# A change to a kernel

A Trainium2 kernel in raw Bass. Each change is traced through the code before it is run; then its result is given, and at the end why.

## The inputs

From the reference program:

~~~python
kernel_name = 'mk_flamingo_gated_d1_seqx_r4_7a1491'
~~~

The reference program's inputs, by name, type and shape:

~~~text
x: float32 [16, 112, 256]
ctx_1024: float32 [16, 375, 256]
mask_Bx1xSxS2_if1: int32 [16, 1, 112, 375]
g_xattn: float32 [1]
g_ffn: float32 [1]
L0_xattn_Wq: float32 [256, 256]
L0_xattn_bq: float32 [256]
L0_xattn_Wo: float32 [256, 256]
L0_xattn_bo: float32 [256]
L0_ffn_rhs: float32 [256, 256]
~~~

## The kernel

This version passes the check below.

~~~python
from contextlib import ExitStack
import concourse.bass as bass
from concourse import mybir
F32 = mybir.dt.float32
BF16 = mybir.dt.bfloat16
I32 = mybir.dt.int32
ALU = mybir.AluOpType
ACT = mybir.ActivationFunctionType
AX_X = mybir.AxisListType.X
MASKED = -(2.0 ** 100)
ROUND = 1.5 * 2.0 ** 23
INT8_MAX = 127.0
LN_EPS = 1e-5
AMAX_FLOOR = 1e-12
LOWEST = -3.0e38
HI, MID, LO = 0, 1, 2
Q_PARTS = (HI, HI, HI, MID, MID, LO)
K_PARTS = (HI, MID, LO, HI, MID, HI)
def flamingo_gated_block(nc, x, ctx_t, mask, g_xattn, g_ffn, wq_t, bq, wo_t, bo, rhs_t, out):
    NB, S, D = x.shape
    KEYS = mask.shape[2]
    P = 128
    DC = D // P
    H = 16
    DK = D // H
    HH = H // 2
    KPAD = 384
    KC = KPAD // P
    CHUNK = [min(P, KEYS - c * P) for c in range(KC)]
    G = 4
    NG = H // G
    UNITS = NG * KC
    TERMS = DK * len(Q_PARTS)
    STACK = TERMS + 3
    VW = DK + 1
    NR, NT, NJ, NP_ = 3, 2, 2, 4
    MB = 4
    assert NB % MB == 0 and NB % 2 == 0
    with ExitStack() as stack_:
        def sb(name, shape, dt=F32):
            return stack_.enter_context(nc.sbuf_tensor(name, shape, dt))
        def bank(name):
            return stack_.enter_context(nc.psum_tensor(name, [P, 512], F32))
        def sem(name):
            return stack_.enter_context(nc.semaphore(name))
        ident = sb("ident", [P, P])
        ident_bf = sb("ident_bf", [P, P], BF16)
        ones = sb("ones", [P, P])
        ones_bf = sb("ones_bf", [P, 2 * H * 2 * KPAD // P], BF16)
        wq_sb = sb("wq_sb", [P, DC, D])
        wo_sb = sb("wo_sb", [P, DC, D])
        bq_sb = sb("bq_sb", [P, DC])
        bq_scaled = sb("bq_scaled", [P, DC])
        bo_row = sb("bo_row", [S, D])
        gates = sb("gates", [S, 2])
        tanh_g = sb("tanh_g", [S, 2])
        rhs_sb = sb("rhs_sb", [P, DC, D])
        rhs_amax = sb("rhs_amax", [P, DC])
        rhs_scale = sb("rhs_scale", [P, DC])
        rhs_inv = sb("rhs_inv", [P, DC])
        rhs_round = sb("rhs_round", [P, DC, D])
        rhs_qt = sb("rhs_qt", [P, DC, D], BF16)
        rhs_q = sb("rhs_q", [P, DC, D], BF16)
        scale_diag = sb("scale_diag", [P, DC, P])
        scale_row = sb("scale_row", [S, D])
        minus_half = sb("minus_half", [S, 1])
        minus_one = sb("minus_one", [S, 1])
        x_sb = sb("x_sb", [S, 2, 2, D])
        x_bo = sb("x_bo", [S, 6, D])
        ctx_sb = sb("ctx_sb", [P, 2, DC, KEYS])
        mask_sb = sb("mask_sb", [S, NB, KEYS], I32)
        penalty = sb("penalty", [S, NB, KPAD], BF16)
        masked_any = sb("masked_any", [S, NB])
        masked_row = sb("masked_row", [S, 1])
        masked_min = sb("masked_min", [1, 1])
        masked_flag = sb("masked_flag", [1, 1], I32)
        stats1 = sb("stats1", [S, 6])
        mv1 = sb("mv1", [S, 2])
        var1 = sb("var1", [S, 1])
        rstd1 = sb("rstd1", [S, 1])
        y_sb = sb("y_sb", [S, D])
        y_t = sb("y_t", [P, DC, S])
        q32 = sb("q32", [P, DC, S])
        q_rest = sb("q_rest", [P, DC, S])
        q_part = sb("q_part", [P, 2, 3, DC, 2, S], BF16)
        k32 = sb("k32", [P, 2, DC, KEYS])
        k_rest = sb("k_rest", [P, DC, KEYS])
        k_part = sb("k_part", [P, 2, 3, DC, 2, KPAD], BF16)
        q_stack = sb("q_stack", [P, 2, H, 2, S], BF16)
        k_stack = sb("k_stack", [P, 2, H, 2, KPAD], BF16)
        v_ones = sb("v_ones", [P, 4, KC, H, VW])
        masked_scores = sb("masked_scores", [S, NR, KEYS], BF16)
        row_max = sb("row_max", [S, 2, H])
        minus_max = sb("minus_max", [S, HH])
        m_rest = sb("m_rest", [S, HH])
        m_part = sb("m_part", [S, 2, 3, HH], BF16)
        m_t = sb("m_t", [3 * HH, 2, S], BF16)
        p_t = sb("p_t", [P, NP_, G * S])
        o_t = sb("o_t", [P, NG * S])
        inv_sum = sb("inv_sum", [S, H])
        attn = sb("attn", [S, D])
        attn_t = sb("attn_t", [P, DC, S])
        x1 = sb("x1", [S, 2, D])
        stats2 = sb("stats2", [S, 6])
        mv2 = sb("mv2", [S, 2])
        var2 = sb("var2", [S, 1])
        rstd2 = sb("rstd2", [S, 1])
        centred = sb("centred", [S, D])
        amax = sb("amax", [S, 1])
        amax_n = sb("amax_n", [S, 1])
        row_scale = sb("row_scale", [S, 2])
        inv_scale = sb("inv_scale", [S, 1])
        to_int = sb("to_int", [S, 1])
        q_low = sb("q_low", [S, D])
        q_round = sb("q_round", [S, D])
        q_int = sb("q_int", [S, D], BF16)
        q_int_t = sb("q_int_t", [P, DC, S], BF16)
        ffn = sb("ffn", [S, D])
        final = sb("final", [S, 2, 2, D])
        rows_ps = [bank(f"rows_ps{i}") for i in range(NR)]
        st_ps = [bank(f"st_ps{i}") for i in range(NT)]
        o_ps = bank("o_ps")
        job_ps = [bank(f"job_ps{i}") for i in range(NJ)]
        s_wq = sem("wq_loaded")
        s_weights = sem("weights_loaded")
        s_gates = sem("gates_loaded")
        s_ident = sem("ident_ready")
        s_const = sem("constants_ready")
        s_ones = sem("ones_rows_landed")
        s_bias = sem("scaled_bias_ready")
        s_tanh = sem("tanh_ready")
        s_bo = sem("gated_bo_ready")
        s_rhs = sem("rhs_quantised")
        s_rhs_t = sem("rhs_transposed")
        s_diag = sem("scale_diag_ready")
        s_scale = sem("scale_broadcast")
        s_setup = sem("setup_banks_read")
        s_x = [sem(f"x_loaded{i}") for i in range(2)]
        s_ctx = [sem(f"ctx_loaded{i}") for i in range(2)]
        s_mask = [sem(f"mask_loaded{i}") for i in range(NB // MB)]
        s_kst = [[sem(f"k_stack_landed{a}{i}") for i in range(2)] for a in range(DC)]
        s_qst = [[sem(f"q_stack_landed{a}{i}") for i in range(2)] for a in range(DC)]
        s_mrow = [[sem(f"max_rows_landed{a}{i}") for i in range(2)] for a in range(DC)]
        s_any = sem("masked_any_ready")
        s_any_t = sem("masked_any_transposed")
        s_flag = sem("masked_flag_ready")
        s_out = [sem(f"out_stored{i}") for i in range(2)]
        s_stats1 = sem("stats1_ready")
        s_rstd1 = sem("rstd1_ready")
        s_y = sem("y_ready")
        s_xbo = sem("x_plus_bo_ready")
        s_pen = sem("penalty_ready")
        s_khi, s_krest, s_kmid, s_klo = (sem(f"k_{n}_ready") for n in ("hi", "rest", "mid", "lo"))
        s_qhi, s_qrest, s_qmid, s_qlo = (sem(f"q_{n}_ready") for n in ("hi", "rest", "mid", "lo"))
        s_rows = sem("row_scores_ready")
        s_max = sem("row_max_ready")
        s_mpart = sem("max_parts_ready")
        s_st = sem("scores_t_ready")
        s_p = sem("p_ready")
        s_pv = sem("pv_done")
        s_o = sem("o_t_copied")
        s_stats2 = sem("stats2_ready")
        s_rstd2 = sem("rstd2_ready")
        s_amax = sem("amax_ready")
        s_toint = sem("to_int_ready")
        s_qround = sem("q_rounded")
        s_qint = sem("q_int_ready")
        s_ffn = sem("ffn_ready")
        s_final = sem("final_ready")
        s_dve = sem("vector_step")
        s_act = sem("scalar_step")
        s_pool = sem("gpsimd_step")
        JOBS = {
            0: [("k0", 4)], 1: [("xt", 4)], 2: [("m1", 0), ("ot", -1)], 3: [("qp", 4)], 4: [("nt", -1)],
            5: [("q8", -2)], 6: [("k1", 4), ("ff", -2)], 7: [("wo", -1)], 8: [("m0", 1)],
            9: [("v0", 3)], 10: [("v1", 3)], 11: [("v2", 3)],
        }
        PERIODS = range(-5, NB + 2)
        MASK_UNITS = ((-4, 5), (-4, 9), (-3, 5), (-3, 9))
        WEIGHT_UNIT, FLAG_UNIT = 2, 8
        ROW_HEADS = (1, 2, 1, 2, 1, 1, 1, 2, 1, 2, 1, 1)
        KINDS = [k for u in range(UNITS) for k, _ in JOBS[u]]
        s_job = {k: sem(f"job_{k}_ready") for k in KINDS}
        s_read = {k: sem(f"job_{k}_read") for k in KINDS}
        order = [(k, t + lag) for t in PERIODS for u in range(UNITS) for k, lag in JOBS[u]
                 if 0 <= t + lag < NB]
        job_at = {job: i for i, job in enumerate(order)}
        def job_bank(kind, b):
            return job_ps[job_at[(kind, b)] % NJ]
        def has(b):
            return 0 <= b < NB
        def heads_in(u):
            return range(sum(ROW_HEADS[:u]), sum(ROW_HEADS[:u + 1]))
        def stacked(eng, landed, j, blocks):
            for a in range(DC):
                eng.wait_ge(landed[a][j % 2], 16 * blocks * (j // 2 + 1))
        block = stack_.enter_context(nc.Block())
        @block.sync
        def _(sp):
            def load_x(j):
                if j >= 2:
                    sp.wait_ge(s_y, 2 * (j - 1))
                    sp.wait_ge(s_xbo, 2 * (j - 1))
                sp.dma_start(x_sb[:, j % 2, :, :], x[2 * j:2 * j + 2].rearrange("b s d -> s b d")
                             ).then_inc(s_x[j % 2], 16)
            def load_ctx(b):
                if b >= 2:
                    sp.wait_ge(s_job["k1"], b - 1)
                sp.dma_start(ctx_sb[:, b % 2, :, :], ctx_t[b]).then_inc(s_ctx[b % 2], 16)
            def load_masks(i):
                sp.dma_start(mask_sb[:, MB * i:MB * (i + 1), :], mask[MB * i:MB * (i + 1)].rearrange("b s k -> s b k")
                             ).then_inc(s_mask[i], 16)
            def fill_stack(j, a, parts, src, dst, landed, ready, which):
                for part in which:
                    sp.wait_ge(ready[part], 2 * j + 2)
                    for i in [i for i, p in enumerate(parts) if p == part]:
                        sp.dma_start(
                            dst[DK * i:DK * (i + 1), j % 2, HH * a:HH * (a + 1), :, :
                                ].rearrange("d h b n -> d (h b n)"),
                            src[:, j % 2, part, a, :, :].rearrange("p b n -> p (b n)")
                        ).then_inc(landed[a][j % 2], 16)
            def fill_k(j, a, which=(HI, MID, LO)):
                fill_stack(j, a, K_PARTS, k_part, k_stack, s_kst, (s_khi, s_kmid, s_klo), which)
            def fill_q(j, a, which=(HI, MID, LO)):
                fill_stack(j, a, Q_PARTS, q_part, q_stack, s_qst, (s_qhi, s_qmid, s_qlo), which)
            def max_rows(b, a):
                sp.wait_ge(s_read[f"m{a}"], b + 1)
                if b >= 4:
                    sp.wait_ge(s_st, UNITS * (b - 3))
                sp.dma_start(q_stack[TERMS:STACK, b // 2 % 2, HH * a:HH * (a + 1), b % 2, :],
                             m_t[:, a, :]).then_inc(s_mrow[a][b % 2], 16)
            sp.dma_start(wq_sb[:], wq_t).then_inc(s_wq, 16)
            load_ctx(0)
            sp.dma_start(bq_sb[:], bq).then_inc(s_wq, 16)
            load_x(0)
            load_ctx(1)
            sp.dma_start(gates[:, 0:1], g_xattn.partition_broadcast(S)).then_inc(s_gates, 16)
            sp.dma_start(gates[:, 1:2], g_ffn.partition_broadcast(S)).then_inc(s_gates, 16)
            sp.dma_start(bo_row[:], bo.partition_broadcast(S)).then_inc(s_gates, 16)
            for i in range(NB // MB):
                load_masks(i)
            load_x(1)
            for dst, src in ((wo_sb, wo_t), (rhs_sb, rhs_t)):
                sp.dma_start(dst[:], src).then_inc(s_weights, 16)
            for t in PERIODS:
                if t % 2 == 0 and 2 <= (t + 6) // 2 < NB // 2:
                    load_x((t + 6) // 2)
                filling = t % 2 == 0 and has(t + 2)
                j = (t + 2) // 2
                if filling:
                    if j == 0:
                        sp.wait_ge(s_const, 3)
                        for i in range(TERMS, STACK):
                            sp.dma_start(k_stack[i:i + 1, :, :, :, :].rearrange("p j h b n -> p (j h b n)"),
                                         ones_bf[:, :]).then_inc(s_ones, 16)
                    if j >= 2:
                        sp.wait_ge(s_st, 2 * UNITS * (j - 1))
                    if j == 0:
                        fill_q(j, 0)
                    fill_k(j, 0, (HI, MID))
                if t % 2 == 1 and has(t + 1):
                    fill_q((t + 1) // 2, 1, (MID, LO))
                if has(t):
                    max_rows(t, 1)
                if 2 <= t + 5 < NB:
                    load_ctx(t + 5)
                if filling:
                    fill_k(j, 0, (LO,))
                    if j > 0:
                        fill_q(j, 0)
                    fill_k(j, 1, (HI,))
                if has(t + 1):
                    max_rows(t + 1, 0)
                if filling:
                    fill_k(j, 1, (MID, LO))
                    fill_q(j, 1, (HI,))
                b = t - 2
                if b == NB - 2:
                    sp.wait_ge(s_final, b + 1)
                    sp.dma_start(out[b], final[:, b // 2 % 2, 0, :]).then_inc(s_out[b // 2 % 2], 16)
                elif b == NB - 1:
                    sp.wait_ge(s_final, b + 1)
                    sp.dma_start(out[b], final[:, b // 2 % 2, 1, :]).then_inc(s_out[b // 2 % 2], 16)
                elif has(b) and b % 2 == 1:
                    sp.wait_ge(s_final, b + 1)
                    sp.dma_start(out[b - 1:b + 1].rearrange("b s d -> s b d"), final[:, b // 2 % 2, :, :]
                                 ).then_inc(s_out[b // 2 % 2], 16)
            stores = [16 * len(range(i, NB // 2, 2)) for i in range(2)]
            stores[(NB // 2 - 1) % 2] += 16
            for i in range(2):
                sp.wait_ge(s_out[i], stores[i])
        @block.tensor
        def _(pe):
            def bank_free(kind, b):
                i = job_at[(kind, b)]
                if i >= NJ:
                    k, bb = order[i - NJ]
                    pe.wait_ge(s_read[k], bb + 1)
            def mm(out_, lhs_t, rhs, start=True, stop=True):
                return nc.tensor.matmul(out_, lhs_t, rhs, start=start, stop=stop, skip_group_check=True)
            def k_projection(b, a):
                pe.wait_ge(s_ctx[b % 2], 16 * (b // 2 + 1))
                for c in range(DC):
                    ins = mm(job_bank(f"k{a}", b)[:, 0:KEYS], wq_sb[:, c, a * P:(a + 1) * P],
                             ctx_sb[:, b % 2, c, :], c == 0, c == DC - 1)
                return ins
            def v_transpose(b, c):
                pe.wait_ge(s_read["k1"], b + 1)
                for a in range(DC):
                    ins = nc.tensor.transpose(job_bank(f"v{c}", b)[0:CHUNK[c], a * P:(a + 1) * P],
                                              k32[:, b % 2, a, c * P:c * P + CHUNK[c]], ident[:, :])
                return ins
            def y_transpose(b):
                pe.wait_ge(s_y, b + 1)
                for c in range(DC):
                    ins = nc.tensor.transpose(job_bank("xt", b)[:, c * S:(c + 1) * S],
                                              y_sb[:, c * P:(c + 1) * P], ident[0:S, 0:S])
                return ins
            def q_projection(b):
                pe.wait_ge(s_read["xt"], b + 1)
                for a in range(DC):
                    for c in range(DC):
                        ins = mm(job_bank("qp", b)[:, a * S:(a + 1) * S], wq_sb[:, c, a * P:(a + 1) * P],
                                 y_t[:, c, :], c == 0, c == DC - 1)
                return ins
            def max_transpose(b, a):
                pe.wait_ge(s_mpart, 2 * b + a + 1)
                return nc.tensor.transpose(job_bank(f"m{a}", b)[0:3 * HH, 0:S // 2].bitcast(BF16),
                                           m_part[:, a, :, :].rearrange("q n h -> q (n h)"),
                                           ident_bf[0:S, 0:S])
            def o_transpose(b):
                pe.wait_ge(s_o, b + 1)
                for g in range(NG):
                    ins = nc.tensor.transpose(job_bank("ot", b)[0:S, g * P:(g + 1) * P],
                                              o_t[:, g * S:(g + 1) * S], ident[:, :])
                return ins
            def attn_transpose(b):
                pe.wait_ge(s_read["ot"], b + 1)
                for c in range(DC):
                    ins = nc.tensor.transpose(job_bank("nt", b)[:, c * S:(c + 1) * S],
                                              attn[:, c * P:(c + 1) * P], ident[0:S, 0:S])
                return ins
            def out_projection(b):
                pe.wait_ge(s_read["nt"], b + 1)
                for c in range(DC):
                    ins = mm(job_bank("wo", b)[0:S, 0:D], attn_t[:, c, :], wo_sb[:, c, :], c == 0, c == DC - 1)
                return ins
            def q_int_transpose(b):
                pe.wait_ge(s_qint, b + 1)
                for c in range(DC):
                    ins = nc.tensor.transpose(
                        job_bank("q8", b)[:, c * S // 2:(c + 1) * S // 2].bitcast(BF16),
                        q_int[:, c * P:(c + 1) * P], ident_bf[0:S, 0:S])
                return ins
            def ffn_product(b):
                pe.wait_ge(s_read["q8"], b + 1)
                for c in range(DC):
                    ins = mm(job_bank("ff", b)[0:S, 0:D], q_int_t[:, c, :], rhs_q[:, c, :], c == 0, c == DC - 1)
                return ins
            run = {
                "k0": lambda b: k_projection(b, 0), "k1": lambda b: k_projection(b, 1),
                "v0": lambda b: v_transpose(b, 0), "v1": lambda b: v_transpose(b, 1),
                "v2": lambda b: v_transpose(b, 2), "xt": y_transpose, "qp": q_projection,
                "m0": lambda b: max_transpose(b, 0), "m1": lambda b: max_transpose(b, 1),
                "ot": o_transpose, "nt": attn_transpose, "wo": out_projection,
                "q8": q_int_transpose, "ff": ffn_product,
            }
            def row_scores(b, h):
                j = b // 2
                if b % 2 == 0 and h % HH == 0:
                    pe.wait_ge(s_kst[h // HH][j % 2], 16 * len(K_PARTS) * (j // 2 + 1))
                    pe.wait_ge(s_qst[h // HH][j % 2], 16 * len(Q_PARTS) * (j // 2 + 1))
                r = H * b + h
                if r >= NR:
                    pe.wait_ge(s_max, r - NR + 1)
                mm(rows_ps[r % NR][0:S, 0:KEYS], q_stack[0:TERMS, j % 2, h, b % 2, :],
                   k_stack[0:TERMS, j % 2, h, b % 2, 0:KEYS]).then_inc(s_rows, 1)
            def scores_t(n, masked):
                b, g, c = n // UNITS, n % UNITS // KC, n % KC
                if c == 0 and g % 2 == 0:
                    pe.wait_ge(s_mrow[g // 2][b % 2], 16 * (b // 2 + 1))
                if n >= NT:
                    pe.wait_ge(s_p, n - NT + 1)
                tile = st_ps[n % NT]
                if masked:
                    mm(tile[:, 0:G * S].rearrange("k (j q) -> k j q", j=G), penalty[:, b, c * P:(c + 1) * P],
                       ident_bf[0:S, 0:S].unsqueeze(1).to_broadcast([S, G, S]), True, False)
                for j in range(G):
                    ins = mm(tile[:, j * S:(j + 1) * S],
                             k_stack[0:STACK, b // 2 % 2, G * g + j, b % 2, c * P:(c + 1) * P],
                             q_stack[0:STACK, b // 2 % 2, G * g + j, b % 2, :], not masked, not masked or j == G - 1)
                ins.then_inc(s_st, 1)
            def pv(n):
                b, g, c = n // UNITS, n % UNITS // KC, n % KC
                if n % UNITS == 0:
                    pe.wait_ge(s_read["v2"], b + 1)
                    if b >= 1:
                        pe.wait_ge(s_o, b)
                pe.wait_ge(s_p, n + 1)
                for j in range(G):
                    ins = mm(o_ps[32 * j:32 * j + VW, g * S:(g + 1) * S],
                             v_ones[0:CHUNK[c], b % 4, c, G * g + j, :],
                             p_t[0:CHUNK[c], n % NP_, j * S:(j + 1) * S], c == 0, c == KC - 1)
                ins.then_inc(s_pv, 1)
            def ffn_weight():
                pe.wait_ge(s_rhs, 1)
                for c in range(DC):
                    for a in range(DC):
                        ins = nc.tensor.transpose(
                            st_ps[0][:, (c * D + a * P) // 2:(c * D + (a + 1) * P) // 2].bitcast(BF16),
                            rhs_qt[:, a, c * P:(c + 1) * P], ident_bf[:, :])
                ins.then_inc(s_rhs_t, 1)
                pe.wait_ge(s_diag, 1)
                for a in range(DC):
                    ins = mm(st_ps[1][0:S, a * P:(a + 1) * P], ones[:, 0:S], scale_diag[:, a, :])
                ins.then_inc(s_scale, 1)
                pe.wait_ge(s_setup, 2)
            def mask_flag():
                pe.wait_ge(s_any, 1)
                nc.tensor.transpose(st_ps[0][0:1, 0:S], masked_row[:, :], ident[0:S, 0:S]).then_inc(s_any_t, 1)
                pe.wait_ge(s_flag, 1)
                return pe.value_load(masked_flag[0:1, 0:1], min_val=0, max_val=1)
            def period(t, units, masked):
                for u in units:
                    n = UNITS * t + u
                    if has(t + 1):
                        for h in heads_in(u):
                            row_scores(t + 1, h)
                    if 0 <= n + 1 < UNITS * NB:
                        scores_t(n + 1, masked)
                    for kind, lag in JOBS[u]:
                        if has(t + lag):
                            bank_free(kind, t + lag)
                            run[kind](t + lag).then_inc(s_job[kind], 1)
                    if 0 <= n - 1 < UNITS * NB:
                        pv(n - 1)
            pe.wait_ge(s_wq, 32)
            pe.wait_ge(s_ident, 2)
            pe.wait_ge(s_const, 3)
            for t in PERIODS:
                units = range(UNITS)
                if t == -1:
                    period(t, range(FLAG_UNIT), False)
                    ffn_weight()
                    pe.wait_ge(s_ones, 48)
                    any_masked = mask_flag()
                    units = range(FLAG_UNIT, UNITS)
                if -1 <= t < NB:
                    with pe.If(any_masked):
                        period(t, units, True)
                    with pe.Else():
                        period(t, units, False)
                else:
                    period(t, units, False)
        @block.scalar
        def _(act):
            step = [0]
            def settle(ins):
                step[0] += 1
                ins.then_inc(s_act, 1)
                act.wait_ge(s_act, step[0])
            def exp(n):
                b, c = n // UNITS, n % KC
                act.wait_ge(s_st, n + 1)
                if n >= NP_:
                    act.wait_ge(s_pv, n - NP_ + 1)
                nc.scalar.activation(p_t[0:CHUNK[c], n % NP_, :], st_ps[n % NT][0:CHUNK[c], 0:G * S],
                                     ACT.Exp).then_inc(s_p, 1)
            def k_copy(b, a):
                act.wait_ge(s_job[f"k{a}"], b + 1)
                if a == 0 and b >= 2:
                    act.wait_ge(s_job["v2"], b - 1)
                    act.wait_ge(s_krest, b - 1)
                nc.scalar.activation(k32[:, b % 2, a, :], job_bank(f"k{a}", b)[:, 0:KEYS], ACT.Identity,
                                     bias=bq_sb[:, a:a + 1]).then_inc(s_read[f"k{a}"], 1)
            def k_high(b):
                if b >= 4:
                    stacked(act, s_kst, b // 2 - 2, len(K_PARTS))
                act.wait_ge(s_read["k0"], b + 1)
                act.wait_ge(s_read["k1"], b + 1)
                nc.scalar.copy(k_part[:, b // 2 % 2, HI, :, b % 2, 0:KEYS], k32[:, b % 2, :, :]).then_inc(s_khi, 1)
            def v_copy(b, c):
                act.wait_ge(s_job[f"v{c}"], b + 1)
                if c == 0 and b >= 4:
                    act.wait_ge(s_pv, UNITS * (b - 3))
                n = CHUNK[c]
                nc.scalar.copy(
                    v_ones[0:n, b % 4, c, :, 0:DK].rearrange("k (a h) d -> k a h d", a=DC),
                    job_bank(f"v{c}", b)[0:n, 0:D].rearrange("k (a d h) -> k a h d", a=DC, d=DK),
                ).then_inc(s_read[f"v{c}"], 1)
            def y_copy(b):
                act.wait_ge(s_job["xt"], b + 1)
                if b >= 1:
                    act.wait_ge(s_job["qp"], b)
                nc.scalar.copy(y_t[:, :, :].rearrange("p c q -> p (c q)"),
                               job_bank("xt", b)[:, 0:DC * S]).then_inc(s_read["xt"], 1)
            def q_copy(b):
                act.wait_ge(s_job["qp"], b + 1)
                if b >= 1:
                    act.wait_ge(s_qrest, b)
                for a in range(DC):
                    ins = nc.scalar.activation(q32[:, a, :], job_bank("qp", b)[:, a * S:(a + 1) * S],
                                               ACT.Identity, bias=bq_scaled[:, a:a + 1], scale=DK ** -0.5)
                ins.then_inc(s_read["qp"], 1)
                act.wait_ge(s_read["qp"], b + 1)
                if b >= 4:
                    stacked(act, s_qst, b // 2 - 2, len(Q_PARTS))
                nc.scalar.copy(q_part[:, b // 2 % 2, HI, :, b % 2, :], q32[:, :, :]).then_inc(s_qhi, 1)
            def max_copy(b, a):
                act.wait_ge(s_job[f"m{a}"], b + 1)
                if b >= 1:
                    act.wait_ge(s_mrow[a][(b - 1) % 2], 16 * ((b - 1) // 2 + 1))
                nc.scalar.copy(m_t[:, a, :], job_bank(f"m{a}", b)[0:3 * HH, 0:S // 2].bitcast(BF16)
                               ).then_inc(s_read[f"m{a}"], 1)
            def o_copy(b):
                act.wait_ge(s_pv, UNITS * (b + 1))
                if b >= 1:
                    act.wait_ge(s_job["ot"], b)
                nc.scalar.copy(o_t[:, :], o_ps[:, 0:NG * S]).then_inc(s_o, 1)
            def attn_copy(b):
                act.wait_ge(s_job["nt"], b + 1)
                if b >= 1:
                    act.wait_ge(s_job["wo"], b)
                nc.scalar.copy(attn_t[:, :, :].rearrange("p c q -> p (c q)"),
                               job_bank("nt", b)[:, 0:DC * S]).then_inc(s_read["nt"], 1)
            def q_int_make(b):
                act.wait_ge(s_qround, b + 1)
                if b >= 1:
                    act.wait_ge(s_job["q8"], b)
                nc.scalar.activation(q_int[:, :], q_round[:, :], ACT.Copy, bias=-ROUND).then_inc(s_qint, 1)
            def q_int_copy(b):
                act.wait_ge(s_job["q8"], b + 1)
                if b >= 1:
                    act.wait_ge(s_job["ff"], b)
                nc.scalar.copy(q_int_t[:, :, :].rearrange("p c q -> p (c q)"),
                               job_bank("q8", b)[:, 0:DC * S // 2].bitcast(BF16)).then_inc(s_read["q8"], 1)
            act.wait_ge(s_wq, 32)
            nc.scalar.mul(bq_scaled[:, :], bq_sb[:, :], DK ** -0.5).then_inc(s_bias, 1)
            act.wait_ge(s_bias, 1)
            act.wait_ge(s_gates, 16 * 3)
            nc.scalar.activation(tanh_g[:, :], gates[:, :], ACT.Tanh).then_inc(s_tanh, 1)
            act.wait_ge(s_tanh, 1)
            nc.scalar.activation(bo_row[:, :], bo_row[:, :], ACT.Copy, scale=tanh_g[:, 0:1]).then_inc(s_bo, 1)
            for t in PERIODS:
                for u in range(UNITS):
                    n = UNITS * t + u
                    if u == 1 and has(t - 1):
                        o_copy(t - 1)
                    if 0 <= n < UNITS * NB:
                        exp(n)
                    if u == 0 and has(t + 4):
                        k_copy(t + 4, 0)
                    if u == 1 and has(t + 4):
                        y_copy(t + 4)
                    if u == 1 and has(t - 2):
                        q_int_make(t - 2)
                    if u == 2 and has(t):
                        max_copy(t, 1)
                    if u == 3 and has(t + 4):
                        q_copy(t + 4)
                    if u == 4 and has(t - 1):
                        attn_copy(t - 1)
                    if u == 5 and has(t - 2):
                        q_int_copy(t - 2)
                    if u == 6 and has(t + 4):
                        k_copy(t + 4, 1)
                    if u == 7 and has(t + 4):
                        k_high(t + 4)
                    if u == 8 and has(t + 1):
                        max_copy(t + 1, 0)
                    if u >= 9 and has(t + 3):
                        if t + 3 == 0 and u == 9:
                            act.wait_ge(s_const, 3)
                        v_copy(t + 3, u - 9)
        @block.vector
        def _(dve):
            step = [0]
            def settle(ins):
                step[0] += 1
                ins.then_inc(s_dve, 1)
                dve.wait_ge(s_dve, step[0])
            def max_of_row(b, h):
                r = H * b + h
                dve.wait_ge(s_rows, r + 1)
                if h == 0:
                    dve.wait_ge(s_pen, b // MB + 1)
                    if b >= 2:
                        dve.wait_ge(s_mpart, 2 * (b - 1))
                nc.vector.tensor_tensor_reduce(
                    out=masked_scores[:, r % NR, :], in0=rows_ps[r % NR][0:S, 0:KEYS],
                    in1=penalty[:, b, 0:KEYS], scale=1.0, scalar=LOWEST, op0=ALU.add, op1=ALU.max,
                    accum_out=row_max[:, b % 2, h:h + 1]).then_inc(s_max, 1)
            def k_mid(b):
                dve.wait_ge(s_krest, b + 1)
                if b >= 4:
                    stacked(dve, s_kst, b // 2 - 2, len(K_PARTS))
                nc.vector.tensor_copy(k_part[:, b // 2 % 2, MID, :, b % 2, 0:KEYS], k_rest[:, :, :]).then_inc(s_kmid, 1)
            def q_mid(b):
                dve.wait_ge(s_qrest, b + 1)
                if b >= 4:
                    stacked(dve, s_qst, b // 2 - 2, len(Q_PARTS))
                nc.vector.tensor_copy(q_part[:, b // 2 % 2, MID, :, b % 2, :], q_rest[:, :, :]).then_inc(s_qmid, 1)
            def x_statistics(b):
                dve.wait_ge(s_x[b // 2 % 2], 16 * (b // 4 + 1))
                settle(nc.vector.bn_stats(stats1[:, :], x_sb[:, b // 2 % 2, b % 2, :]))
                if b >= 1:
                    dve.wait_ge(s_rstd1, b)
                    dve.wait_ge(s_y, b)
                nc.vector.bn_aggr(mv1[:, :], stats1[:, :]).then_inc(s_stats1, 1)
            def normalise(b):
                dve.wait_ge(s_stats1, b + 1)
                dve.wait_ge(s_rstd1, b + 1)
                if b >= 1:
                    dve.wait_ge(s_job["xt"], b)
                nc.vector.tensor_scalar(y_sb[:, :], x_sb[:, b // 2 % 2, b % 2, :], mv1[:, 0:1], rstd1[:, 0:1],
                                        ALU.subtract, ALU.mult).then_inc(s_y, 1)
            def make_penalties(i):
                bs = slice(MB * i, MB * (i + 1))
                dve.wait_ge(s_mask[i], 16)
                nc.vector.tensor_scalar(penalty[:, bs, 0:KEYS], mask_sb[:, bs, :], 0.0, MASKED,
                                        ALU.is_equal, ALU.mult).then_inc(s_pen, 1)
                dve.wait_ge(s_pen, i + 1)
                settle(nc.vector.tensor_reduce(masked_any[:, bs], penalty[:, bs, 0:KEYS], AX_X, ALU.min))
            def mask_flag():
                nc.vector.tensor_reduce(masked_row[:, :], masked_any[:, :], AX_X, ALU.min).then_inc(s_any, 1)
                dve.wait_ge(s_any_t, 1)
                settle(nc.vector.tensor_reduce(masked_min[:, :], st_ps[0][0:1, 0:S], AX_X, ALU.min))
                nc.vector.tensor_scalar(masked_flag[:, :], masked_min[:, :], 0.0, None,
                                        ALU.is_lt).then_inc(s_flag, 1)
            def divide_by_sum(b):
                dve.wait_ge(s_job["ot"], b + 1)
                o = job_bank("ot", b)[0:S, :].rearrange("q (h w) -> q h w", h=H)
                settle(nc.vector.reciprocal(inv_sum[:, :], o[:, :, DK]))
                if b >= 1:
                    dve.wait_ge(s_job["nt"], b)
                ins = nc.vector.tensor_tensor(attn[:, :].rearrange("q (h d) -> q h d", h=H), o[:, :, 0:DK],
                                              inv_sum[:, :].unsqueeze(2).to_broadcast([S, H, DK]), ALU.mult)
                ins.then_inc(s_read["ot"], 1)
                dve.wait_ge(s_read["ot"], b + 1)
            def gated_residual(b):
                dve.wait_ge(s_job["wo"], b + 1)
                dve.wait_ge(s_xbo, b + 1)
                if b >= 2:
                    dve.wait_ge(s_final, b - 1)
                nc.vector.scalar_tensor_tensor(out=x1[:, b % 2, :], in0=job_bank("wo", b)[0:S, 0:D],
                                               scalar=tanh_g[:, 0:1], in1=x_bo[:, b % 6, :],
                                               op0=ALU.mult, op1=ALU.add).then_inc(s_read["wo"], 1)
                dve.wait_ge(s_read["wo"], b + 1)
                settle(nc.vector.bn_stats(stats2[:, :], x1[:, b % 2, :]))
            def centre(b):
                if b >= 1:
                    dve.wait_ge(s_rstd2, b)
                nc.vector.bn_aggr(mv2[:, :], stats2[:, :]).then_inc(s_stats2, 1)
                dve.wait_ge(s_stats2, b + 1)
                if b >= 1:
                    dve.wait_ge(s_qround, b)
                settle(nc.vector.tensor_scalar(centred[:, :], x1[:, b % 2, :], mv2[:, 0:1], None, ALU.subtract))
                nc.vector.tensor_reduce(amax[:, :], centred[:, :], AX_X, ALU.max,
                                        apply_absolute_value=True).then_inc(s_amax, 1)
            def round_rows(b):
                dve.wait_ge(s_toint, b + 1)
                settle(nc.vector.tensor_scalar(q_low[:, :], centred[:, :], to_int[:, 0:1], INT8_MAX,
                                               ALU.mult, ALU.min))
                if b >= 1:
                    dve.wait_ge(s_qint, b)
                nc.vector.tensor_scalar(q_round[:, :], q_low[:, :], -INT8_MAX, ROUND,
                                        ALU.max, ALU.add).then_inc(s_qround, 1)
            def ffn_scale(b):
                dve.wait_ge(s_job["ff"], b + 1)
                dve.wait_ge(s_toint, b + 1)
                if b >= 1:
                    dve.wait_ge(s_final, b)
                nc.vector.scalar_tensor_tensor(out=ffn[:, :], in0=job_bank("ff", b)[0:S, 0:D],
                                               scalar=row_scale[:, b % 2:b % 2 + 1], in1=scale_row[:, :],
                                               op0=ALU.mult, op1=ALU.mult).then_inc(s_read["ff"], 1)
            def ffn_weight():
                dve.wait_ge(s_weights, 16 * 2)
                settle(nc.vector.tensor_reduce(rhs_amax[:, :], rhs_sb[:, :, :], AX_X, ALU.max,
                                               apply_absolute_value=True))
                settle(nc.vector.tensor_scalar(rhs_scale[:, :], rhs_amax[:, :], AMAX_FLOOR, 1.0 / INT8_MAX,
                                               ALU.max, ALU.mult))
                settle(nc.vector.reciprocal(rhs_inv[:, :], rhs_scale[:, :]))
                for a in range(DC):
                    ins = nc.vector.tensor_scalar(rhs_round[:, a, :], rhs_sb[:, a, :], rhs_inv[:, a:a + 1],
                                                  INT8_MAX, ALU.mult, ALU.min)
                settle(ins)
                settle(nc.vector.tensor_scalar(rhs_sb[:, :, :], rhs_round[:, :, :], -INT8_MAX, ROUND,
                                               ALU.max, ALU.add))
                nc.vector.tensor_scalar(rhs_qt[:, :, :], rhs_sb[:, :, :], -ROUND, None, ALU.add).then_inc(s_rhs, 1)
                dve.wait_ge(s_ident, 2)
                for a in range(DC):
                    ins = nc.vector.tensor_scalar(scale_diag[:, a, :], ident[:, :], rhs_scale[:, a:a + 1], None,
                                                  ALU.mult)
                ins.then_inc(s_diag, 1)
            def ffn_weight_rows():
                dve.wait_ge(s_rhs_t, 1)
                nc.vector.tensor_copy(rhs_q[:, :, :].rearrange("p c n -> p (c n)"),
                                      st_ps[0][:, 0:DC * D // 2].bitcast(BF16)).then_inc(s_setup, 1)
                dve.wait_ge(s_scale, 1)
                dve.wait_ge(s_tanh, 1)
                nc.vector.tensor_scalar(scale_row[:, :], st_ps[1][0:S, 0:D], tanh_g[:, 1:2], None,
                                        ALU.mult).then_inc(s_setup, 1)
                dve.wait_ge(s_setup, 2)
            nc.vector.memset(o_ps[:, :], 0.0).then_inc(s_const, 1)
            nc.vector.memset(v_ones[:, :, :, :, DK:VW], 1.0).then_inc(s_const, 1)
            for t in PERIODS:
                for u in range(UNITS):
                    heads = list(heads_in(u)) if has(t + 1) else []
                    if (t, u) == (-1, WEIGHT_UNIT):
                        ffn_weight()
                    if (t, u) == (-1, FLAG_UNIT):
                        ffn_weight_rows()
                        mask_flag()
                    if u == 0 and has(t - 2):
                        round_rows(t - 2)
                    if u == 3 and has(t - 1):
                        divide_by_sum(t - 1)
                    if u == 7 and has(t - 2):
                        ffn_scale(t - 2)
                    if u == 8 and has(t - 1):
                        gated_residual(t - 1)
                    for h in heads:
                        max_of_row(t + 1, h)
                    if u == 4 and has(t + 5):
                        x_statistics(t + 5)
                    if u == 5 and has(t + 4):
                        q_mid(t + 4)
                    if (t, u) in MASK_UNITS:
                        make_penalties(MASK_UNITS.index((t, u)))
                    if u == 8 and has(t - 1):
                        centre(t - 1)
                    if t == -4 and u == 8:
                        normalise(t + 5)
                    if u == 9 and has(t + 4):
                        k_mid(t + 4)
                    if u == 11 and has(t + 5) and t != -4:
                        normalise(t + 5)
        @block.gpsimd
        def _(pool):
            step = [0]
            def settle(ins):
                step[0] += 1
                ins.then_inc(s_pool, 1)
                pool.wait_ge(s_pool, step[0])
            def k_rest_of(b):
                pool.wait_ge(s_khi, b + 1)
                if b >= 1:
                    pool.wait_ge(s_kmid, b)
                    pool.wait_ge(s_klo, b)
                nc.gpsimd.tensor_tensor(k_rest[:, :, :], k32[:, b % 2, :, :], k_part[:, b // 2 % 2, HI, :, b % 2, 0:KEYS],
                                        ALU.subtract).then_inc(s_krest, 1)
            def k_low(b):
                pool.wait_ge(s_krest, b + 1)
                pool.wait_ge(s_kmid, b + 1)
                nc.gpsimd.tensor_tensor(k_part[:, b // 2 % 2, LO, :, b % 2, 0:KEYS], k_rest[:, :, :],
                                        k_part[:, b // 2 % 2, MID, :, b % 2, 0:KEYS], ALU.subtract).then_inc(s_klo, 1)
            def q_rest_of(b):
                pool.wait_ge(s_qhi, b + 1)
                if b >= 1:
                    pool.wait_ge(s_qmid, b)
                    pool.wait_ge(s_qlo, b)
                nc.gpsimd.tensor_tensor(q_rest[:, :, :], q32[:, :, :], q_part[:, b // 2 % 2, HI, :, b % 2, :],
                                        ALU.subtract).then_inc(s_qrest, 1)
            def q_low_of(b):
                pool.wait_ge(s_qrest, b + 1)
                pool.wait_ge(s_qmid, b + 1)
                nc.gpsimd.tensor_tensor(q_part[:, b // 2 % 2, LO, :, b % 2, :], q_rest[:, :, :], q_part[:, b // 2 % 2, MID, :, b % 2, :],
                                        ALU.subtract).then_inc(s_qlo, 1)
            def split_max(b, a):
                pool.wait_ge(s_max, H * b + HH * (a + 1))
                if b >= 1:
                    pool.wait_ge(s_job[f"m{a}"], b)
                nc.gpsimd.tensor_scalar(m_part[:, a, HI, :], row_max[:, b % 2, HH * a:HH * (a + 1)],
                                        -1.0, 1.0, ALU.mult, ALU.mult)
                settle(nc.gpsimd.tensor_scalar(minus_max[:, :], row_max[:, b % 2, HH * a:HH * (a + 1)],
                                               -1.0, 1.0, ALU.mult, ALU.mult))
                settle(nc.gpsimd.tensor_tensor(m_rest[:, :], minus_max[:, :], m_part[:, a, HI, :], ALU.subtract))
                settle(nc.gpsimd.tensor_copy(m_part[:, a, MID, :], m_rest[:, :]))
                nc.gpsimd.tensor_tensor(m_part[:, a, LO, :], m_rest[:, :], m_part[:, a, MID, :],
                                        ALU.subtract).then_inc(s_mpart, 1)
                pool.wait_ge(s_mpart, 2 * b + a + 1)
            def add_bo(b):
                pool.wait_ge(s_bo, 1)
                pool.wait_ge(s_x[b // 2 % 2], 16 * (b // 4 + 1))
                if b >= 6:
                    pool.wait_ge(s_read["wo"], b - 5)
                nc.gpsimd.tensor_tensor(x_bo[:, b % 6, :], x_sb[:, b // 2 % 2, b % 2, :], bo_row[:, :],
                                        ALU.add).then_inc(s_xbo, 1)
            def rstd_of_x(b):
                pool.wait_ge(s_stats1, b + 1)
                if b >= 1:
                    pool.wait_ge(s_y, b)
                settle(nc.gpsimd.tensor_scalar(var1[:, :], mv1[:, 1:2], LN_EPS, 1.0, ALU.add, ALU.mult))
                nc.gpsimd.tensor_tensor(rstd1[:, :], var1[:, :], minus_half[:, :], ALU.pow).then_inc(s_rstd1, 1)
            def rstd_of_x1(b):
                pool.wait_ge(s_stats2, b + 1)
                settle(nc.gpsimd.tensor_scalar(var2[:, :], mv2[:, 1:2], LN_EPS, 1.0, ALU.add, ALU.mult))
                if b >= 1:
                    pool.wait_ge(s_toint, b)
                nc.gpsimd.tensor_tensor(rstd2[:, :], var2[:, :], minus_half[:, :], ALU.pow).then_inc(s_rstd2, 1)
            def quant_scale(b):
                pool.wait_ge(s_rstd2, b + 1)
                pool.wait_ge(s_amax, b + 1)
                settle(nc.gpsimd.tensor_scalar(amax_n[:, :], amax[:, :], rstd2[:, 0:1], AMAX_FLOOR,
                                               ALU.mult, ALU.max))
                if b >= 2:
                    pool.wait_ge(s_read["ff"], b - 1)
                settle(nc.gpsimd.tensor_scalar(row_scale[:, b % 2:b % 2 + 1], amax_n[:, :], 1.0 / INT8_MAX, 1.0,
                                               ALU.mult, ALU.mult))
                settle(nc.gpsimd.tensor_tensor(inv_scale[:, :], row_scale[:, b % 2:b % 2 + 1], minus_one[:, :],
                                               ALU.pow))
                if b >= 1:
                    pool.wait_ge(s_qround, b)
                nc.gpsimd.tensor_tensor(to_int[:, :], inv_scale[:, :], rstd2[:, :], ALU.mult).then_inc(s_toint, 1)
            def add_up(b):
                pool.wait_ge(s_read["ff"], b + 1)
                if b >= 4:
                    pool.wait_ge(s_out[b // 2 % 2], 16 * (b // 4))
                nc.gpsimd.tensor_tensor(final[:, b // 2 % 2, b % 2, :], ffn[:, :], x1[:, b % 2, :],
                                        ALU.add).then_inc(s_final, 1)
            settle(nc.gpsimd.memset(ones[:, :], 1.0))
            settle(nc.gpsimd.memset(ident[:, :], 0.0))
            nc.gpsimd.affine_select(out=ident[:, :], in_=ident[:, :], compare_op=ALU.not_equal, fill=1.0,
                                    base=0, pattern=[[-1, P]], channel_multiplier=1).then_inc(s_ident, 1)
            pool.wait_ge(s_ident, 1)
            nc.gpsimd.tensor_copy(ident_bf[:, :], ident[:, :]).then_inc(s_ident, 1)
            settle(nc.gpsimd.memset(minus_half[:, :], -0.5))
            settle(nc.gpsimd.memset(ones_bf[:, :], 1.0))
            settle(nc.gpsimd.memset(minus_one[:, :], -1.0))
            settle(nc.gpsimd.memset(k_part[:, :, :, :, :, KEYS:KPAD].rearrange("p j n a b k -> p (j n a b) k"), 0.0))
            pool.wait_ge(s_ident, 2)
            nc.gpsimd.memset(penalty[:, :, KEYS:KPAD], 0.0).then_inc(s_const, 1)
            for t in PERIODS:
                for u in range(UNITS):
                    if u == 0 and has(t):
                        split_max(t, 1)
                    if u == 2 and has(t + 4):
                        add_bo(t + 4)
                    if u == 4 and has(t + 4):
                        q_rest_of(t + 4)
                    if u == 5 and has(t + 5):
                        rstd_of_x(t + 5)
                    if u == 6 and has(t + 4):
                        q_low_of(t + 4)
                    if u == 6 and has(t + 1):
                        split_max(t + 1, 0)
                    if u == 7 and has(t + 4):
                        k_rest_of(t + 4)
                    if u == 9 and has(t - 1):
                        rstd_of_x1(t - 1)
                        quant_scale(t - 1)
                    if u == 9 and has(t - 2):
                        add_up(t - 2)
                    if u == 10 and has(t + 4):
                        k_low(t + 4)
def kernel(x, ctx_1024, mask_Bx1xSxS2_if1, g_xattn, g_ffn, L0_xattn_Wq, L0_xattn_bq, L0_xattn_Wo, L0_xattn_bo,
           L0_ffn_rhs):
    import numpy as _np
    import concourse.bacc as _bacc
    from concourse import mybir as _mybir
    from concourse.bass_utils import run_bass_kernel_spmd as _run
    nb, s, d = x.shape
    keys = ctx_1024.shape[1]
    c, heads = d // 128, 16
    dk, hh = d // heads, heads // (d // 128)
    def rows_first(w):
        return w.reshape(c, 128, w.shape[1]).transpose(1, 0, 2)
    wq_t = _np.asarray(L0_xattn_Wq).reshape(c, hh, dk, d).transpose(3, 0, 2, 1).reshape(d, d)
    bq = _np.asarray(L0_xattn_bq).reshape(c, hh, dk).transpose(2, 1, 0).reshape(128, c)
    arrays = {
        "x_in": _np.asarray(x),
        "ctx_t_in": _np.asarray(ctx_1024).reshape(nb, keys, c, 128).transpose(0, 3, 2, 1),
        "mask_in": _np.asarray(mask_Bx1xSxS2_if1).reshape(nb, s, keys),
        "g_xattn_in": _np.asarray(g_xattn),
        "g_ffn_in": _np.asarray(g_ffn),
        "wq_t_in": rows_first(wq_t),
        "bq_in": bq,
        "wo_t_in": rows_first(_np.asarray(L0_xattn_Wo).T),
        "bo_in": _np.asarray(L0_xattn_bo),
        "rhs_t_in": rows_first(_np.asarray(L0_ffn_rhs).T),
    }
    arrays = {k: _np.ascontiguousarray(v) for k, v in arrays.items()}
    nc = _bacc.Bacc("TRN2", target_bir_lowering=False, num_devices=1)
    args = [nc.dram_tensor(k, v.shape, _mybir.dt.from_np(v.dtype), kind="ExternalInput").ap()
            for k, v in arrays.items()]
    out = nc.dram_tensor("out_dram", (nb, s, d), _mybir.dt.float32, kind="ExternalOutput").ap()
    flamingo_gated_block(nc, *args, out)
    r = _run(nc, [arrays], core_ids=[0])
    return r.results[0]["out_dram"]
~~~

## The check

Each version is built for the chip and then run in the instruction-level simulator with its race detector on. The run must end, and the outputs must be finite and agree with the reference within bounds. A version can fail by a data race, a semaphore race, a deadlock, NaN or inf, wrong values, a read of memory that it has not written, or a refusal by the build. The simulator fills memory that was never written with NaN and refuses most reads of bytes that still belong to an earlier tile. The race detector takes semaphore waits and drains, with what follows from them, as order. Queue order serves between TensorE's matmuls and transposes, except in the row-tile case below; on another engine it does not order a compute instruction's write after an earlier compute instruction's read, whatever the distance. It also counts as data races, when nothing orders them, two engines on one PSUM bank and 32-partition quadrant, reads included; two matmuls from different row tiles of one tiling mode into one bank and quadrant; and two Pool instructions in which different Q7 cores both read or both write the same 16 partitions, the cores being counted from each operand's start partition. A wait on an engine's compute instruction covers its earlier compute instructions. Most reads of SBUF or PSUM bytes last written under another tensor's name are refused, padding included.

## Change 1, to the kernel above

~~~diff
--- before.py
+++ after.py
@@ -176,7 +176,7 @@
             9: [("v0", 3)], 10: [("v1", 3)], 11: [("v2", 3)],
         }
         PERIODS = range(-5, NB + 2)
-        MASK_UNITS = ((-4, 5), (-4, 9), (-3, 5), (-3, 9))
+        MASK_UNITS = ((-4, 0), (-4, 9), (-3, 0), (-2, 0))
         WEIGHT_UNIT, FLAG_UNIT = 2, 8
         ROW_HEADS = (1, 2, 1, 2, 1, 1, 1, 2, 1, 2, 1, 1)
         KINDS = [k for u in range(UNITS) for k, _ in JOBS[u]]
@@ -729,11 +729,11 @@
                         make_penalties(MASK_UNITS.index((t, u)))
                     if u == 8 and has(t - 1):
                         centre(t - 1)
-                    if t == -4 and u == 8:
+                    if t <= -3 and u == 8 and has(t + 5):
                         normalise(t + 5)
                     if u == 9 and has(t + 4):
                         k_mid(t + 4)
-                    if u == 11 and has(t + 5) and t != -4:
+                    if u == 11 and has(t + 5) and t not in (-4, -3):
                         normalise(t + 5)
         @block.gpsimd
         def _(pool):
~~~

### Trace

1. Hunk 1 moves the four `make_penalties` calls to (-4,0), (-4,9), (-3,0), (-2,0); it touches `mask_sb`, `penalty`, `masked_any`, `s_mask`, `s_pen`. Hunk 2 changes the guard of the first `normalise` call from `t == -4 and u == 8` to `t <= -3 and u == 8 and has(t + 5)`. It also changes the second to `u == 11 and has(t + 5) and t not in (-4, -3)`. Both touch `y_sb`, `s_y` and reads of `x_sb`, `mv1`, `rstd1`.

2. Penalties. Is each one made before its first use? `max_of_row(0, 0)` runs at t=-1 and waits `s_pen` >= 1; block 12 waits 4. The last call is at (-2,0), ahead of t=-1 on the Vector queue. `mask_flag` at (-1,8) reads `masked_any`, and each of its writes is settled. `index((t, u))` still yields 0, 1, 2, 3, so `dve.wait_ge(s_pen, i + 1)` keeps its count. TensorE reads `penalty` only after the flag. This closes.

3. Can the earlier penalty at (-4,0) stall in a cycle? It waits `s_mask[0]` >= 16. SP issues `load_masks` before its period loop, and the waits before that are none, since `load_x(0)`, `load_x(1)` and the first two `load_ctx` calls have no wait. No cycle.

4. Calls of `normalise` by hand. At t=-5, `has(0)` holds. At u=8, `t <= -3` is true, so `normalise(0)` runs. At u=11, t=-5 is not in (-4, -3), so `normalise(0)` runs again. At t=-4, u=8 gives block 1 and u=11 is excluded. At t=-3, u=8 gives block 2 and u=11 is excluded. At t=-2 only u=11 gives block 3, and so on to block NB-1. Block 0 is thus normalised twice and every other block once.

5. Semaphore count. Each call ends `.then_inc(s_y, 1)`. After t=-5 `s_y` is 2, where the consumers expect 1. After block 1 it is 3, after block b it is b+2. All waits on `s_y` are `wait_ge`, so the surplus blocks nobody, but each for 2 or more is now met one block early.

6. Does anything order the second write of `y_sb` with TensorE? `y_transpose(0)` has `pe.wait_ge(s_y, b + 1)`, that is 1, met by the first call. TensorE's other waits before it (`s_wq`, `s_ident`, `s_const`, `s_ctx`) do not follow the second call. The second call has no wait on `s_job["xt"]`, since that stands under `if b >= 1`. So the transpose's read and the second write are unordered. The values are equal, but the accesses still race.

7. Does block 1 have the same trouble with differing values? `y_transpose(1)` at t=-3 waits `s_y` >= 2, which the second `normalise(0)` supplies. `normalise(1)` writes `y_sb` at (-4,8) after `s_job["xt"]` >= 1, and only raises `s_y` to 3. TensorE between these runs k0, xt, qp, k1, v0.. of the early blocks, whose copies come from ScalarE and do not depend on `normalise(1)`. The read of `y_sb` for block 1 is therefore unordered with the write it needs. It could return block 0 rows on an unlucky schedule, and the same holds for later blocks.

8. Other readers of `s_y`. `load_x(2)` waits `s_y` >= 2 and `s_xbo` >= 2, then overwrites `x_sb` slot 0, while `normalise(1)` reads that slot; the first wait no longer covers that read. `x_statistics(1)` waits `s_y` >= 1, and its settled `bn_stats` comes behind the second call, so `mv1` is not overwritten under it. `rstd_of_x(1)` waits `s_stats1` >= 2, which also lies behind the second call, so `rstd1` is covered.

9. Could the earlier `normalise(2)` at (-3,8) hang? It needs `s_rstd1` >= 3, from Pool at (-3,5), behind `q_rest_of(1)`. That needs `q_copy(1)`, which needs qp(1) and xt(1), in turn `s_y` >= 2. `q_mid(1)` is at u=5, ahead of it. `s_job["xt"]` >= 2 comes from (-3,1). The chain ends, with no cycle.

10. Ranking. The accesses of `y_sb` in steps 6 and 7 are unordered on every schedule as waits go; stale values depend on timing. All increments of `s_y` come from one engine in order, so a semaphore race is less apt. The forecast is a data race on `y_sb` between VectorE and TensorE, from block 0's duplicate normalisation.

Verdict before the run: it fails with a data race (chance of passing: 3 in 100).

### Result

The version failed with a data race.

~~~text
RaceCondition: Single-core race (core 0)
WRITE(y_sb) without proper synchronization with prior op WRITE(y_sb) which is DVE instruction #5, but this WRITE is only synchronized with DVE instructions through #4.
Prior Instruction I-8862 : DVE TensorScalarPtr wait:S[rstd1_ready]>=1 out=[dt.float32@y_sb_set:[[256, 112], [1, 256]]] in=[dt.float32@x_sb_set:[[1024, 112], [1, 256]], dt.float32@mv1_set:[[2, 112], [1, 1]], dt.float32@rstd1_set:[[1, 112], [1, 1]]] op0=AluOpType.subtract reverse0=False op1=AluOpType.mult reverse1=False apply_transpose=False is_tensor_scalar_addr=False is_scalar_tensor_tensor=False is_tensor_tensor_scan=False negate_second_output=False  update:S[y_ready]++1
Current Instruction I-8865 : DVE TensorScalarPtr wait:S[rstd1_ready]>=1 out=[dt.float32@y_sb_set:[[256, 112], [1, 256]]] in=[dt.float32@x_sb_set:[[1024, 112], [1, 256]], dt.float32@mv1_set:[[2, 112], [1, 1]], dt.float32@rstd1_set:[[1, 112], [1, 1]]] op0=AluOpType.subtract reverse0=False op1=AluOpType.mult reverse1=False apply_transpose=False is_tensor_scalar_addr=False is_scalar_tensor_tensor=False is_tensor_tensor_scan=False negate_second_output=False  update:S[y_ready]++1
~~~

## Trying a fix

Step 4 found it: both printed instructions are `normalise(0)`, at (-5,8) and (-5,11). VectorE #1-#4 are two memsets, `bn_stats` and `bn_aggr`; #5 is the first `y_sb` write. The second's waits, `s_stats1` >= 1 and `s_rstd1` >= 1, cover only #4. The `u == 11` guard must exclude -5.

~~~diff
--- before.py
+++ after.py
@@ -734,5 +734,5 @@
                     if u == 9 and has(t + 4):
                         k_mid(t + 4)
-                    if u == 11 and has(t + 5) and t not in (-4, -3):
+                    if u == 11 and has(t + 5) and t > -3:
                         normalise(t + 5)
         @block.gpsimd
~~~

Blocks 0, 1 and 2 are normalised once at u=8, later blocks once at u=11, so `s_y` is again b+1 after block b and its waits regain their meaning. Block 0 needs only `x_statistics(0)` at (-5,4) and Pool's `rstd_of_x(0)` at (-5,5). Block 2's chain through `q_rest_of(1)` needs only `s_y` >= 2, given at (-4,8). The moved penalties wait on unconditional loads. A second hidden fault looks unlikely. Chance of passing: 95 in 100.

The patched version passed the check.

The pass confirms the cause; the patched version was not run on a chip. It cures the fault, adds no order and gives up nothing of the change: block 0 keeps its call at u=8. "must exclude -5" is too strong, since the `u == 8` guard could exclude it instead. "needs only `s_y` >= 2" is false: `q_rest_of(1)` also waits `s_qhi` >= 2, `s_qmid` >= 1 and `s_qlo` >= 1.

## Why change 1 failed

The check's rule decides: waits and drains make order on VectorE, while queue order there does not protect a rewrite. In the kernel before the change each block was normalised once. For b >= 1, `dve.wait_ge(s_job["xt"], b)` follows TensorE's own `s_y` wait, so it ordered each write after the previous one.

The reported pair stores the same values. A chip could still be harmed through the shifted count of `s_y`, which lets `y_transpose(1)` read `y_sb` before block 1 is there. The code settles that missing order; the effect is not run.

The trace in hindsight. The forecast was right. Step 4 decided it, by finding block 0 "normalised twice".

Step 10 names the race "between VectorE and TensorE"; the reported pair is two VectorE writes of `y_sb`, which no step tested.

Step 7 lists "v0.." among TensorE's work before `y_transpose(1)`; v0 of block 0 is at (-3,9), after that transpose at (-3,1). Its conclusion survives.

Step 1 says that hunk 1 moves "the four `make_penalties` calls"; it moves three, since the second was at (-4,9) before as well.

Step 3 counts "`load_x(1)`" before the masks; it follows them, and has no wait either.

Step 8 leaves the `x_sb` read before `load_x(2)` open. `s_xbo` >= 2 covers it: `add_bo(1)` follows `k_low(0)`, which waits for `k_mid(0)`, issued after `normalise(1)`.

The failing run stopped at the two writes and does not test steps 6 and 7. The patched version lacks their fault, having one `s_y` increment per block.

To carry over. When loop guards that split one call between two places are edited, list every trip that has a block for the call, the first included, and check that exactly one guard holds. A duplicate call can write again with no wait that covers the first write, as here, and its extra increment shifts every later count of its semaphore.
